# A change to a kernel

A Trainium2 kernel in Tile. Each change is traced through the code before it is run; then its result is given, and at the end why.

## The inputs

From the reference program:

~~~python
kernel_name = 'mk_prb_d1_jaxref_r4_a6d52a'
~~~

The reference program's inputs, by name, type and shape:

~~~text
L0_attn_x: float32 [1, 4096, 256]
L0_attn_Wq: float32 [256, 256]
L0_attn_bq: float32 [256]
L0_attn_Wk: float32 [256, 256]
L0_attn_bk: float32 [256]
L0_attn_Wv: float32 [256, 256]
L0_attn_bv: float32 [256]
L0_attn_Wo: float32 [256, 256]
L0_attn_bo: float32 [256]
L0_attn_gamma: float32 [256]
L0_attn_beta: float32 [256]
L0_attn_W1: float32 [256, 1024]
L0_attn_b1: float32 [1024]
L0_attn_W2: float32 [1024, 256]
L0_attn_b2: float32 [256]
L0_ffn_gate_w: float32 [8, 256]
L0_ffn_gate_b: float32 [8]
L0_ffn_up_w: float32 [8, 816, 256]
L0_ffn_up_b: float32 [8, 816]
L0_ffn_gp_w: float32 [8, 816, 256]
L0_ffn_gp_b: float32 [8, 816]
L0_ffn_down_w: float32 [8, 256, 816]
L0_ffn_down_b: float32 [8, 256]
~~~

## The kernel

This version passes the check below.

~~~python
from contextlib import ExitStack
import concourse.bass as bass
import concourse.tile as tile
from concourse import mybir
from concourse.masks import make_identity
from concourse._compat import with_exitstack
F32 = mybir.dt.float32
F16 = mybir.dt.float16
I32 = mybir.dt.int32
AF = mybir.ActivationFunctionType
ALU = mybir.AluOpType
AX = mybir.AxisListType
ET = mybir.EngineType
PSUM = bass.MemoryType.PSUM
P = 128
S = 4096
D = 256
DC = D // P
H = 8
DH = D // H
WIN = 64
F1 = 1024
FC1 = F1 // P
E = 8
FE = 816
FCE = -(-FE // P)
FP = FCE * P
NT = S // P
G = 512
NG = S // G
TG = G // P
B = 2 * P
TB = B // P
BLOCKS = (2 * S - E) // B + E
MOST = S // B
HALF = BLOCKS * TB
GW, UW, BW = 0, DC * FP, 2 * DC * FP
GU = BW + 2 * FCE
DN = FCE * D + D
HQ = 4
AHEAD = 3
EPS = 1e-5
MASKED = -1e30
LOWEST = -3e38
@with_exitstack
def block_kernel(ctx: ExitStack, tc: tile.TileContext, a: dict, out: bass.AP):
    nc = tc.nc
    right = tc.default_side
    left = bass.opposite_side(right)
    def pool(stack, name, side=left, bufs=1, **kw):
        return stack.enter_context(
            tc.tile_pool(name=name, bufs=bufs, side=side, reuse_waits="tile", **kw)
        )
    const = pool(ctx, "const")
    small = pool(ctx, "small", bufs=2)
    wexp = pool(ctx, "wexp", bufs=2)
    dram = ctx.enter_context(tc.tile_pool(name="dram", bufs=1, space=bass.MemoryType.DRAM))
    psm = ctx.enter_context(tc.tile_pool(name="psm", bufs=7, space=PSUM))
    pso = ctx.enter_context(tc.tile_pool(name="pso", bufs=1, space=PSUM))
    xnd = dram.tile([S, D], F32, tag="xnd", name="xnd")
    x1d = dram.tile([S, D], F32, tag="x1d", name="x1d")
    done = dram.tile([BLOCKS * B, D], F32, tag="done", name="done")
    def rows(table, at, n):
        return table[at * P : (at + n) * P, :].rearrange("(t p) d -> p t d", p=P)
    def bank(name):
        return psm.tile([P, G], F32, tag="bank", name=name)
    def halves(pb):
        return pb.rearrange("p (t n) -> p t n", t=2)
    ident = const.tile([P, P], F32, tag="ident", name="ident")
    make_identity(nc, ident)
    def column(name, n):
        t = const.tile([P, n], F32, tag=name, name=name)
        nc.scalar.dma_start(out=t, in_=a[name])
        return t
    def row(name, n=D, where=const, queue=nc.scalar):
        t = where.tile([P, n], F32, tag=name, name=name)
        queue.dma_start(out=t, in_=a[name].partition_broadcast(P))
        return t
    def matrix(where, name, n, chunks, queue=nc.scalar):
        t = where.tile([P, chunks, n], F32, tag=name, name=name)
        queue.dma_start(out=t, in_=a[name].rearrange("(c p) n -> p c n", p=P))
        return t
    gate_w = matrix(const, "gate_w", P // TG, DC)
    gate_b = row("gate_b", E)
    bq, bk = column("bq", DC), column("bk", DC)
    slot = [const.tile([P, NT], I32, tag=f"slot{k}", name=f"slot{k}") for k in range(2)]
    share = [const.tile([P, NT], F32, tag=f"share{k}", name=f"share{k}") for k in range(2)]
    expert = const.tile([P, BLOCKS], I32, tag="expert", name="expert")
    token = const.tile([P, HALF], I32, tag="token", name="token")
    mv2 = const.tile([P, NT, 2], F32, tag="mv2", name="mv2")
    def bcast(ap, n, at):
        shape = list(ap.shape)
        shape.insert(at, n)
        return ap.unsqueeze(at).to_broadcast(shape)
    def rstd_of(mv, n, name):
        ve = small.tile([P, n], F32, tag=f"ve{n}", name=f"ve_{name}")
        nc.vector.tensor_scalar(ve, mv[:, :, 1], EPS, None, ALU.add)
        y = small.tile([P, n], F32, tag=f"y{n}", name=f"y_{name}")
        nc.scalar.activation(y, ve, AF.Sqrt)
        nc.vector.reciprocal(y, y)
        t = small.tile([P, n], F32, tag=f"t{n}", name=f"t_{name}")
        nc.vector.tensor_tensor(t, y, y, ALU.mult)
        nc.vector.tensor_tensor(t, t, ve, ALU.mult)
        nc.vector.tensor_scalar(t, t, -0.5, 1.5, ALU.mult, ALU.add)
        r = small.tile([P, n], F32, tag=f"r{n}", name=f"r_{name}")
        nc.vector.tensor_tensor(r, y, t, ALU.mult)
        return r
    def moments(mv, x, name):
        st = small.tile([P, 6], F32, tag="st", name=f"st_{name}")
        nc.vector.bn_stats(st, x)
        nc.vector.bn_aggr(mv, st)
    order = ctx.enter_context(ExitStack())
    order.enter_context(tc.manual_schedule(engines={ET.PE}))
    def load_gu(b):
        e = nc.sync.value_load(expert[0:1, b : b + 1], min_val=0, max_val=E - 1)
        w = wexp.tile([P, GU], F32, tag="wg", name=f"wg{b}")
        nc.sync.dma_start(
            out=w, in_=a["gate_up"][bass.ds(e, 1), :, :].rearrange("e p n -> p (e n)")
        )
        return w
    def load_down(b):
        e = nc.sync.value_load(expert[0:1, b : b + 1], min_val=0, max_val=E - 1)
        w = wexp.tile([P, DN], F32, tag="wd", name=f"wd{b}")
        nc.sync.dma_start(out=w, in_=a["down"][bass.ds(e, 1), :, :].rearrange("e p n -> p (e n)"))
        return w
    att = ctx.enter_context(ExitStack())
    wqkv = pool(att, "wqkv", right)
    Wk, Wq = matrix(wqkv, "Wk", D, DC), matrix(wqkv, "Wq", D, DC)
    Wv, Wo = matrix(wqkv, "Wv", D, DC), matrix(wqkv, "Wo", D, DC)
    bv, bo = row("bv", where=wqkv), row("bo", where=wqkv)
    bqs = wqkv.tile([P, DC], F32, tag="bqs", name="bqs")
    nc.vector.tensor_scalar(bqs, bq, float(DH) ** -0.5, None, ALU.mult)
    xnT = wqkv.tile([P, DC, S + 2 * WIN], F32, tag="xnT", name="xnT")
    nc.gpsimd.memset(xnT[:, :, 0:WIN], 0.0)
    nc.gpsimd.memset(xnT[:, :, S + WIN :], 0.0)
    mask = wqkv.tile([P, 4, 2 * P], F32, tag="mask", name="mask")
    nc.gpsimd.memset(mask, 0.0)
    for kind in range(4):
        def keep(base, step, channel, m=mask[:, kind, :]):
            nc.gpsimd.affine_select(
                out=m,
                in_=m,
                compare_op=ALU.is_ge,
                fill=MASKED,
                base=base,
                pattern=[[step, 2 * P]],
                channel_multiplier=channel,
            )
        keep(0, 1, -1)
        keep(2 * WIN, -1, 1)
        if kind == 0:
            keep(-WIN, 1, 0)
        if kind == 3:
            keep(2 * P - WIN - 1, -1, 0)
    kv = pool(att, "kv", right)
    kts, qts, vts = {}, {}, {}
    def project(w, lo, n, name):
        for c in range(DC):
            pb = bank(f"{name}_{c}")
            for k in range(DC):
                nc.tensor.matmul(
                    pb[:, 0:n],
                    w[:, k, c * P : (c + 1) * P],
                    xnT[:, k, lo : lo + n],
                    start=(k == 0),
                    stop=(k == DC - 1),
                )
            yield c, pb
    def keys(g):
        n = G if g < NG else P
        if g < NG:
            kts[g] = kv.tile([P, DC, G + P], F32, tag="kt", name=f"kt{g}", bufs=AHEAD + 1)
        for c, pb in project(Wk, g * G, n, f"k{g}"):
            if g < NG:
                nc.scalar.activation(kts[g][:, c, 0:G], pb, AF.Identity, bias=bk[:, c : c + 1])
            if g > 0:
                nc.scalar.activation(
                    kts[g - 1][:, c, G:], pb[:, 0:P], AF.Identity, bias=bk[:, c : c + 1]
                )
    def queries(g, early):
        qts[g] = kv.tile([P, DC, G], F32, tag="qt", name=f"qt{g}", bufs=AHEAD)
        for c, pb in project(Wq, WIN + g * G, G, f"q{g}"):
            if early:
                nc.scalar.activation(
                    qts[g][:, c, :],
                    pb,
                    AF.Identity,
                    bias=bqs[:, c : c + 1],
                    scale=float(DH) ** -0.5,
                )
            else:
                nc.vector.tensor_scalar(
                    qts[g][:, c, :], pb, bq[:, c : c + 1], float(DH) ** -0.5, ALU.add, ALU.mult
                )
    def values(b, n):
        vt = kv.tile([P, n, D], F32, tag=f"vt{n}", name=f"vt{b}", bufs=8 if n == 2 else 1)
        pb = halves(bank(f"v{b}"))
        for t in range(n):
            for k in range(DC):
                nc.tensor.matmul(
                    pb[:, t, :],
                    xnT[:, k, (b + t) * P : (b + t + 1) * P],
                    Wv[:, k, :],
                    start=(k == 0),
                    stop=(k == DC - 1),
                )
        nc.vector.tensor_tensor(vt, pb[:, 0:n, :], bcast(bv, n, 1), ALU.add)
        for t in range(n):
            vts[b + t] = vt[:, t, :]
    with ExitStack() as early:
        route = pool(early, "route")
        def cube(name):
            return route.tile([P, NT, E], F32, tag=name, name=name)
        def col(name):
            return route.tile([P, NT], F32, tag=name, name=name)
        lg = cube("lg")
        with ExitStack() as ln:
            xin = pool(ln, "xin", bufs=3)
            mvs, xs, xns = {}, {}, {}
            def stats(g):
                xs[g] = xin.tile([P, TG, D], F32, tag="x", name=f"x{g}")
                nc.sync.dma_start(out=xs[g], in_=rows(a["x"], g * TG, TG))
                mvs[g] = small.tile([P, TG, 2], F32, tag="mv", name=f"mv{g}")
                for t in range(TG):
                    moments(mvs[g][:, t, :], xs[g][:, t, :], f"a{g}_{t}")
            def normal(g):
                r = rstd_of(mvs[g], TG, f"a{g}")
                shift = small.tile([P, TG], F32, tag="shift", name=f"shift{g}")
                nc.vector.scalar_tensor_tensor(
                    shift, mvs[g][:, :, 0], -1.0, r, ALU.mult, ALU.mult
                )
                xns[g] = xin.tile([P, TG, D], F32, tag="xn", name=f"xn{g}", bufs=2)
                for t in range(TG):
                    nc.scalar.activation(
                        xns[g][:, t, :],
                        xs[g][:, t, :],
                        AF.Identity,
                        bias=shift[:, t : t + 1],
                        scale=r[:, t : t + 1],
                    )
                nc.sync.dma_start(out=rows(xnd, g * TG, TG), in_=xns[g])
            def turn(g):
                for c in range(DC):
                    pt = bank(f"ptx{g}_{c}")
                    for t in range(TG):
                        nc.tensor.transpose(
                            pt[:, t * P : (t + 1) * P], xns[g][:, t, c * P : (c + 1) * P], ident
                        )
                    to = xnT[:, c, WIN + g * G : WIN + (g + 1) * G]
                    if c % 2:
                        nc.vector.tensor_copy(to, pt)
                    else:
                        nc.scalar.copy(to, pt)
            def logits(g):
                pl = bank(f"pl{g}")
                n = P // TG
                for c in range(DC):
                    for t in range(TG):
                        lo = WIN + g * G + t * P
                        nc.tensor.matmul(
                            pl[t * n : (t + 1) * n, 0:P],
                            gate_w[:, c, :],
                            xnT[:, c, lo : lo + P],
                            start=(c == 0),
                            stop=(c == DC - 1),
                        )
                lt = route.tile([P, P], F32, tag="lt", name=f"lt{g}", bufs=2)
                nc.vector.tensor_copy(lt, pl[:, 0:P])
                nc.tensor.transpose(pl[:, P : 2 * P], lt, ident)
                nc.vector.tensor_tensor(
                    lg[:, g * TG : (g + 1) * TG, :],
                    pl[:, P : 2 * P].rearrange("p (t n) -> p t n", t=TG)[:, :, 0:E],
                    bcast(gate_b, TG, 1),
                    ALU.add,
                )
            between = {
                2: lambda: keys(0),
                3: lambda: queries(0, True),
                4: lambda: (values(0, 1), values(1, 2), values(3, 2)),
                5: lambda: keys(1),
            }
            stats(0)
            for g in range(NG):
                if g + 1 < NG:
                    stats(g + 1)
                normal(g)
                turn(g)
                if g > 0:
                    logits(g - 1)
                between.get(g, lambda: None)()
            logits(NG - 1)
        queries(1, True)
        values(5, 2)
        values(7, 2)
        keys(2)
        idx = route.tile([P, NT, E], F32, tag="idx", name="idx")
        for e in range(E):
            nc.gpsimd.memset(idx[:, :, e : e + 1], float(e - E))
        def wide(t):
            return bcast(t, E, 2)
        m1 = col("m1")
        nc.vector.tensor_reduce(m1, lg, AX.X, ALU.max)
        sc = cube("sc")
        nc.vector.tensor_tensor(sc, lg, wide(m1), ALU.subtract)
        nc.scalar.activation(sc, sc, AF.Exp)
        def largest(name, values, most):
            hot = cube(name)
            nc.vector.tensor_tensor(hot, values, wide(most), ALU.is_equal)
            nc.vector.tensor_tensor(hot, hot, idx, ALU.mult)
            first = col(f"{name}i")
            nc.vector.tensor_reduce(first, hot, AX.X, ALU.min)
            nc.vector.tensor_tensor(hot, idx, wide(first), ALU.is_equal)
            return hot
        hot1 = largest("hot1", lg, m1)
        rest = cube("rest")
        nc.vector.scalar_tensor_tensor(rest, hot1, LOWEST, lg, ALU.mult, ALU.add)
        m2 = col("m2")
        nc.vector.tensor_reduce(m2, rest, AX.X, ALU.max)
        hot2 = largest("hot2", rest, m2)
        both = cube("both")
        nc.vector.tensor_tensor(both, hot1, hot2, ALU.add)
        PAD = NT // 2
        run = [
            route.tile([P, PAD + NT, E], F32, tag=f"run{k}", name=f"run{k}") for k in range(2)
        ]
        for k in range(2):
            nc.gpsimd.memset(run[k][:, 0:PAD, :], 0.0)
        nc.vector.tensor_copy(run[0][:, PAD:, :], both)
        step, at = 1, 0
        while step < NT:
            nc.vector.tensor_tensor(
                run[1 - at][:, PAD:, :],
                run[at][:, PAD:, :],
                run[at][:, PAD - step : PAD + NT - step, :],
                ALU.add,
            )
            step, at = 2 * step, 1 - at
        upto = run[at]
        below = route.tile([P, P], F32, tag="below", name="below")
        ones = route.tile([P, P], F32, tag="ones", name="ones")
        nc.gpsimd.memset(ones, 1.0)
        nc.gpsimd.memset(below, 1.0)
        nc.gpsimd.affine_select(
            out=below,
            in_=below,
            compare_op=ALU.is_gt,
            fill=0.0,
            base=0,
            pattern=[[1, P]],
            channel_multiplier=-1,
        )
        count = bank("count")
        for k, m in enumerate((below, ones)):
            nc.tensor.matmul(
                count[:, k * E : (k + 1) * E], m, upto[:, PAD + NT - 1, :], start=True, stop=True
            )
        queries(2, True)
        values(9, 2)
        values(11, 2)
        edge = route.tile([P, MOST], F32, tag="edge", name="edge")
        for k in range(MOST):
            nc.gpsimd.memset(edge[:, k : k + 1], float(k * B))
        counts = route.tile([P, 2, E], F32, tag="counts", name="counts")
        nc.vector.tensor_copy(counts, count[:, 0 : 2 * E].rearrange("p (k e) -> p k e", k=2))
        more = route.tile([P, E, MOST], F32, tag="more", name="more")
        nc.vector.tensor_tensor(
            more, bcast(counts[:, 1, :], MOST, 2), bcast(edge, E, 1), ALU.is_gt
        )
        ends = [route.tile([P, E + E], F32, tag=f"ends{k}", name=f"ends{k}") for k in range(2)]
        for k in range(2):
            nc.gpsimd.memset(ends[k][:, 0:E], 0.0)
        nc.vector.tensor_reduce(ends[0][:, E:], more, AX.X, ALU.add)
        step, at = 1, 0
        while step < E:
            nc.vector.tensor_tensor(
                ends[1 - at][:, E:],
                ends[at][:, E:],
                ends[at][:, E - step : 2 * E - step],
                ALU.add,
            )
            step, at = 2 * step, 1 - at
        end = ends[at]
        base = route.tile([P, E], F32, tag="base", name="base")
        nc.vector.scalar_tensor_tensor(
            base, end[:, E - 1 : 2 * E - 1], float(B), counts[:, 0, :], ALU.mult, ALU.add
        )
        place = cube("place")
        nc.vector.tensor_tensor(place, upto[:, PAD:, :], both, ALU.subtract)
        nc.vector.tensor_tensor(place, place, bcast(base, NT, 1), ALU.add)
        def counted(name, pattern, base, channel, shape):
            whole = route.tile([P] + shape, I32, tag=f"{name}_i", name=f"{name}_i")
            nc.gpsimd.iota(whole, pattern, base=base, channel_multiplier=channel)
            t = route.tile([P] + shape, F16, tag=name, name=name)
            nc.gpsimd.tensor_copy(t, whole)
            return t
        row_of = counted("row_of", [[1, P]], 0, 0, [P])
        col_of = counted("col_of", [[1, HALF]], 0, 0, [HALF])
        number = counted("number", [[P, NT]], -S // 2, 1, [NT])
        hots = pool(early, "hots", bufs=2)
        found = bank("found")
        QT = NT // 2
        for k, hot in enumerate((hot1, hot2)):
            at_k = cube("at")
            nc.vector.tensor_tensor(at_k, hot, place, ALU.mult)
            slot_f = col("slot_f")
            nc.vector.tensor_reduce(slot_f, at_k, AX.X, ALU.add)
            nc.vector.tensor_copy(slot[k], slot_f)
            part = route.tile([P, 2, NT], I32, tag="part", name=f"part{k}")
            nc.vector.tensor_scalar(part[:, 0, :], slot[k], P - 1, None, ALU.bitwise_and)
            nc.vector.tensor_scalar(part[:, 1, :], slot[k], 7, None, ALU.arith_shift_right)
            part_f = route.tile([P, 2, NT], F16, tag="part_f", name=f"part_f{k}")
            nc.vector.tensor_copy(part_f, part)
            for h in range(2):
                q = slice(h * QT, (h + 1) * QT)
                in_row = hots.tile([P, QT, P], F16, tag="in_row", name=f"in_row{k}_{h}")
                nc.vector.tensor_tensor(
                    in_row, bcast(row_of, QT, 1), bcast(part_f[:, 0, q], P, 2), ALU.is_equal
                )
                in_col = hots.tile([P, QT, HALF], F16, tag="in_col", name=f"in_col{k}_{h}")
                nc.vector.tensor_tensor(
                    in_col, bcast(col_of, QT, 1), bcast(part_f[:, 1, q], HALF, 2), ALU.is_equal
                )
                nc.vector.tensor_tensor(in_col, in_col, bcast(number[:, q], HALF, 2), ALU.mult)
                for i in range(QT):
                    nc.tensor.matmul(
                        found[:, 0:HALF],
                        in_row[:, i, :],
                        in_col[:, i, :],
                        start=(k == 0 and h == 0 and i == 0),
                        stop=(k == 1 and h == 1 and i == QT - 1),
                    )
        nc.vector.tensor_scalar(token, found[:, 0:HALF], float(S // 2), None, ALU.add)
        blocks = route.tile([P, BLOCKS], F32, tag="blocks", name="blocks")
        for k in range(BLOCKS):
            nc.gpsimd.memset(blocks[:, k : k + 1], float(k))
        ended = route.tile([P, BLOCKS, E - 1], F32, tag="ended", name="ended")
        nc.vector.tensor_tensor(
            ended, bcast(blocks, E - 1, 2), bcast(end[:, E : 2 * E - 1], BLOCKS, 1), ALU.is_ge
        )
        expert_f = route.tile([P, BLOCKS], F32, tag="expert_f", name="expert_f")
        nc.vector.tensor_reduce(expert_f, ended, AX.X, ALU.add)
        nc.vector.tensor_copy(expert, expert_f)
        gus = {b: load_gu(b) for b in range(2)}
        downs = {0: load_down(0)}
        z = col("z")
        nc.vector.tensor_reduce(z, sc, AX.X, ALU.add)
        nc.vector.reciprocal(z, z)
        nc.vector.tensor_tensor(sc, sc, wide(z), ALU.mult)
        nc.vector.tensor_tensor(rest, sc, both, ALU.mult)
        tot = col("tot")
        nc.vector.tensor_reduce(tot, rest, AX.X, ALU.add)
        nc.vector.tensor_scalar(tot, tot, 1e-20, None, ALU.add)
        nc.vector.reciprocal(tot, tot)
        nc.vector.tensor_tensor(sc, rest, wide(tot), ALU.mult)
        for k, hot in enumerate((hot1, hot2)):
            of_k = cube("of")
            nc.vector.tensor_tensor(of_k, hot, sc, ALU.mult)
            nc.vector.tensor_reduce(share[k], of_k, AX.X, ALU.add)
    he = pool(ctx, "he", bufs=2)
    sp = pool(att, "sp", right, bufs=2)
    def gather(b):
        x = he.tile([P, TB, D], F32, tag="xs", name=f"xs{b}", bufs=3)
        for t in range(TB):
            i = b * TB + t
            nc.gpsimd.indirect_dma_start(
                out=x[:, t, :],
                out_offset=None,
                in_=xnd,
                in_offset=bass.IndirectOffsetOnAxis(ap=token[:, i : i + 1], axis=0),
            )
        return x
    def turned(b, x):
        pt = halves(bank(f"pts{b}"))
        for c in range(DC):
            for t in range(TB):
                nc.tensor.transpose(
                    pt[:, c, t * P : (t + 1) * P], x[:, t, c * P : (c + 1) * P], ident
                )
        xT = he.tile([P, DC, B], F32, tag="xsT", name=f"xsT{b}")
        nc.vector.tensor_copy(xT, pt)
        return xT
    def glu(b, f, w, xT, hT):
        pb = halves(bank(f"gu{b}_{f}"))
        for k, at in enumerate((GW, UW)):
            for c in range(DC):
                lo = at + c * FP + f * P
                nc.tensor.matmul(
                    pb[:, k, :],
                    w[:, lo : lo + P],
                    xT[:, c, :],
                    start=(c == 0),
                    stop=(c == DC - 1),
                )
        gb, ub = BW + f, BW + FCE + f
        gs = he.tile([P, B], F32, tag="gs", name=f"gs{b}_{f}", bufs=3)
        nc.scalar.activation(gs, pb[:, 0, :], AF.Identity, bias=w[:, gb : gb + 1])
        nc.vector.scalar_tensor_tensor(
            hT[:, f, :], pb[:, 1, :], w[:, ub : ub + 1], gs, ALU.add, ALU.mult
        )
    def silu(hT, lo, hi):
        nc.scalar.activation(hT[:, lo:hi, :], hT[:, lo:hi, :], AF.Silu)
    def down(b, w, hT):
        pd = halves(bank(f"pe{b}"))
        for t in range(TB):
            for f in range(FCE):
                nc.tensor.matmul(
                    pd[:, t, :],
                    hT[:, f, t * P : (t + 1) * P],
                    w[:, f * D : (f + 1) * D],
                    start=(f == 0),
                    stop=(f == FCE - 1),
                )
        y = he.tile([P, TB, D], F32, tag="y", name=f"y{b}")
        nc.vector.tensor_tensor(y, pd, bcast(w[:, FCE * D :], TB, 1), ALU.add)
        nc.sync.dma_start(out=rows(done, b * TB, TB), in_=y)
    def scores(i, hq):
        g = i // TG
        ps = [halves(bank(f"ps{i}_{hq}_{hh}")) for hh in range(HQ)]
        for j in range(2):
            lo = (i + j) % TG * P
            for hh in range(HQ):
                r = slice(hh * DH, (hh + 1) * DH)
                nc.tensor.matmul(
                    ps[hh][:, j, :],
                    qts[g][r, hq, lo : lo + P],
                    kts[g][r, hq, lo : lo + 2 * P],
                    start=True,
                    stop=True,
                )
        kind = 0 if i == 0 else 2 if i == NT - 2 else 1
        pr = sp.tile([P, HQ, 2, 2 * P], F32, tag="pr", name=f"pr{i}_{hq}")
        nm = sp.tile([P, 2, HQ], F32, tag="nm", name=f"nm{i}_{hq}")
        sums = sp.tile([P, 2, HQ], F32, tag="sums", name=f"sums{i}_{hq}")
        for hh in range(HQ):
            for j in range(2):
                nc.vector.tensor_tensor_reduce(
                    out=pr[:, hh, j, :],
                    in0=ps[hh][:, j, :],
                    in1=mask[:, kind + j, :],
                    scale=-1.0,
                    scalar=-LOWEST,
                    op0=ALU.add,
                    op1=ALU.min,
                    accum_out=nm[:, j, hh : hh + 1],
                )
        return pr, nm, sums
    def exps(pr, nm, sums, lo, hi):
        for n in range(lo, hi):
            hh, j = n // 2, n % 2
            nc.scalar.activation(
                pr[:, hh, j, :],
                pr[:, hh, j, :],
                AF.Exp,
                bias=nm[:, j, hh : hh + 1],
                scale=-1.0,
                accum_out=sums[:, j, hh : hh + 1],
            )
    def scale(i, hq, pr, sums):
        rec = sp.tile([P, 2, HQ], F32, tag="rec", name=f"rec{i}_{hq}")
        nc.vector.reciprocal(rec, sums)
        for j in range(2):
            for hh in range(HQ):
                nc.vector.tensor_scalar(
                    pr[:, hh, j, :], pr[:, hh, j, :], rec[:, j, hh : hh + 1], None, ALU.mult
                )
    def flip(i, hq, j, pr):
        prT = []
        for k in range(2):
            pb = bank(f"pT{i}_{hq}_{j}{k}")
            for hh in range(HQ):
                nc.tensor.transpose(
                    pb[:, hh * P : (hh + 1) * P], pr[:, hh, j, k * P : (k + 1) * P], ident
                )
            t = sp.tile([P, G], F32, tag="prT", name=f"prT{i}_{hq}_{j}{k}", bufs=4)
            if k:
                nc.vector.tensor_copy(t, pb)
            else:
                nc.scalar.copy(t, pb)
            prT.append(t)
        return prT
    def weigh(i, hq, j, prT, po):
        for k in range(2):
            for hh in range(HQ):
                h = hq * HQ + hh
                nc.tensor.matmul(
                    po[hh * DH : (hh + 1) * DH, j, hq, :],
                    vts[i + j + k][:, h * DH : (h + 1) * DH],
                    prT[k][:, hh * P : (hh + 1) * P],
                    start=(k == 0),
                    stop=(k == 1),
                )
    def outputs(i, j, po):
        oT = sp.tile([P, DC, P], F32, tag="oT", name=f"oT{i + j}")
        nc.scalar.copy(oT, po[:, j, :, :])
        return oT
    def residual(i):
        res = sp.tile([P, 2, D], F32, tag="res", name=f"res{i}")
        nc.sync.dma_start(out=res, in_=rows(xnd, i, 2))
        nc.gpsimd.tensor_tensor(res, res, bcast(bo, 2, 1), ALU.add)
        return res
    def closing(i, oTs, res):
        pw = halves(bank(f"wo{i}"))
        for j in range(2):
            for c in range(DC):
                nc.tensor.matmul(
                    pw[:, j, :], oTs[j][:, c, :], Wo[:, c, :], start=(c == 0), stop=(c == DC - 1)
                )
        nc.vector.tensor_tensor(res, pw, res, ALU.add)
        for j in range(2):
            moments(mv2[:, i + j, :], res[:, j, :], f"b{i + j}")
        nc.sync.dma_start(out=rows(x1d, i, 2), in_=res)
    def second_norm(g):
        acc = accp.tile([P, TG, D], F32, tag="acc", name=f"acc{g}")
        nc.sync.dma_start(out=acc, in_=rows(a["x"], g * TG, TG))
        nc.gpsimd.tensor_tensor(acc, acc, bcast(b2, TG, 1), ALU.add)
        x2 = accp.tile([P, TG, D], F32, tag="x2", name=f"x2_{g}", bufs=2)
        nc.sync.dma_start(out=x2, in_=rows(x1d, g * TG, TG))
        for t in range(TG):
            i = g * TG + t
            nc.vector.tensor_scalar(
                x2[:, t, :],
                x2[:, t, :],
                mv2[:, i, 0:1],
                r2[:, i : i + 1],
                ALU.subtract,
                ALU.mult,
            )
        nc.vector.tensor_tensor(x2, x2, bcast(gamma, TG, 1), ALU.mult)
        nc.gpsimd.tensor_tensor(x2, x2, bcast(beta, TG, 1), ALU.add)
        nc.gpsimd.tensor_tensor(acc, acc, x2, ALU.add)
        return acc, x2
    def turned2(g, x2):
        x2T = hf.tile([P, DC, G], F32, tag="x2T", name=f"x2T{g}")
        for c in range(DC):
            pt = bank(f"pt2_{g}_{c}")
            for t in range(TG):
                nc.tensor.transpose(
                    pt[:, t * P : (t + 1) * P], x2[:, t, c * P : (c + 1) * P], ident
                )
            nc.vector.tensor_copy(x2T[:, c, :], pt)
        return x2T
    def hidden(g, x2T):
        hT = hf.tile([P, FC1, G], F32, tag="hf", name=f"hf{g}")
        for f in range(FC1):
            ph = bank(f"ph{g}_{f}")
            for c in range(DC):
                nc.tensor.matmul(
                    ph,
                    W1[:, c, f * P : (f + 1) * P],
                    x2T[:, c, :],
                    start=(c == 0),
                    stop=(c == DC - 1),
                )
            nc.scalar.activation(hT[:, f, :], ph, AF.Gelu, bias=b1[:, f : f + 1])
        return hT
    def second(g, acc, hT):
        for t in range(TG):
            i = g * TG + t
            for k in range(2):
                y = got.tile([P, D], F32, tag="got", name=f"got{i}_{k}")
                nc.gpsimd.indirect_dma_start(
                    out=y,
                    out_offset=None,
                    in_=done,
                    in_offset=bass.IndirectOffsetOnAxis(ap=slot[k][:, i : i + 1], axis=0),
                )
                nc.vector.scalar_tensor_tensor(
                    acc[:, t, :], y, share[k][:, i : i + 1], acc[:, t, :], ALU.mult, ALU.add
                )
        for t in range(0, TG, 2):
            pd = halves(bank(f"pd{g}_{t}"))
            for u in range(2):
                for f in range(FC1):
                    nc.tensor.matmul(
                        pd[:, u, :],
                        hT[:, f, (t + u) * P : (t + u + 1) * P],
                        W2[:, f, :],
                        start=(f == 0),
                        stop=(f == FC1 - 1),
                    )
            nc.vector.tensor_tensor(acc[:, t : t + 2, :], pd, acc[:, t : t + 2, :], ALU.add)
            nc.sync.dma_start(out=rows(out, g * TG + t, 2), in_=acc[:, t : t + 2, :])
    xs = {b: gather(b) for b in range(2)}
    res = {0: residual(0)}
    middle = ctx.enter_context(ExitStack())
    middle.enter_context(tc.manual_schedule(engines={ET.Activation, ET.DVE, ET.SP}))
    xT = {0: turned(0, xs[0])}
    hTs, pos, oTs = {}, {}, {}
    x2s = {}
    STEPS = NT
    for b in range(BLOCKS):
        i, hq = b // 2 * 2, b % 2
        attends = b < STEPS
        hTs[b] = he.tile([P, FCE, B], F32, tag="hT", name=f"hT{b}")
        def chunk(f):
            glu(b, f, gus[b], xT[b], hTs[b])
        if b + 2 < BLOCKS:
            xs[b + 2] = gather(b + 2)
        if attends:
            pr, nm, sums = scores(i, hq)
            exps(pr, nm, sums, 0, 3)
        chunk(0)
        if attends:
            exps(pr, nm, sums, 3, 6)
        chunk(1)
        if attends:
            exps(pr, nm, sums, 6, 8)
        if hq == 0 and i - 2 in res:
            closing(i - 2, oTs.pop(i - 2), res.pop(i - 2))
            if i < STEPS:
                res[i] = residual(i)
        if attends:
            scale(i, hq, pr, sums)
        if b == STEPS:
            att.close()
            wf = pool(ctx, "wf", right)
            hf = pool(ctx, "hf", right, bufs=2)
            accp = pool(ctx, "accp", right, bufs=3)
            got = pool(ctx, "got", right, bufs=8)
            W1 = matrix(wf, "W1", F1, DC, nc.sync)
            W2 = matrix(wf, "W2", D, FC1, nc.sync)
            b1 = wf.tile([P, FC1], F32, tag="b1", name="b1")
            nc.sync.dma_start(out=b1, in_=a["b1"])
            gamma, beta, b2 = (row(n, D, wf, nc.sync) for n in ("gamma", "beta", "b2"))
        if b == STEPS + 1:
            r2 = rstd_of(mv2, NT, "b")
            x2s[0] = second_norm(0)
        if b == STEPS + 3:
            x2s[1] = second_norm(1)
        if b > 0:
            down(b - 1, downs.pop(b - 1), hTs.pop(b - 1))
        if b + 1 < BLOCKS:
            downs[b + 1] = load_down(b + 1)
            xT[b + 1] = turned(b + 1, xs.pop(b + 1))
        g = b // TG
        if attends and g + AHEAD <= NG:
            ahead = g + AHEAD
            if b % TG == 0:
                keys(ahead)
            elif ahead < NG and b % TG == 1:
                values(ahead * TG + 1, 2)
            elif ahead < NG and b % TG == 2:
                values(ahead * TG + 3, 2)
            elif ahead < NG:
                queries(ahead, False)
        chunk(2)
        if attends:
            if hq == 0:
                pos[i] = pso.tile([P, 2, DC, P], F32, tag="po", name=f"po{i}")
            prT0 = flip(i, hq, 0, pr)
        chunk(3)
        silu(hTs[b], 0, 2)
        if attends:
            prT1 = flip(i, hq, 1, pr)
        chunk(4)
        if attends:
            weigh(i, hq, 0, prT0, pos[i])
        chunk(5)
        silu(hTs[b], 2, 4)
        if attends:
            weigh(i, hq, 1, prT1, pos[i])
            if hq == 1:
                oTs[i] = [outputs(i, j, pos[i]) for j in range(2)]
        chunk(6)
        silu(hTs[b], 4, FCE - 1)
        silu(hTs[b], FCE - 1, FCE)
        if b + 2 < BLOCKS:
            gus[b + 2] = load_gu(b + 2)
    middle.close()
    b = BLOCKS - 1
    x2T = turned2(0, x2s[0][1])
    down(b, downs.pop(b), hTs.pop(b))
    hf_before = None
    for g in range(NG):
        hT = hidden(g, x2T)
        if g + 1 < NG:
            x2T = turned2(g + 1, x2s[g + 1][1])
        if g > 0:
            second(g - 1, x2s.pop(g - 1)[0], hf_before)
        if g + 2 < NG:
            x2s[g + 2] = second_norm(g + 2)
        hf_before = hT
    second(NG - 1, x2s.pop(NG - 1)[0], hf_before)
def kernel(**inputs):
    import numpy as np
    import concourse.bacc as bacc
    from concourse.bass_utils import run_bass_kernel_spmd
    v = {k.replace("L0_attn_", "").replace("L0_ffn_", ""): np.asarray(x) for k, x in inputs.items()}
    def chunks(b, n):
        b = b.reshape(-1, n)
        b = np.pad(b, ((0, 0), (0, -n % P)))
        return b.reshape(-1, P).T
    def rows(m, n):
        m = np.pad(m, ((0, 0), (0, -m.shape[1] % P), (0, 0)))
        return m.reshape(E, -1, P, n).transpose(0, 2, 1, 3).reshape(E, P, -1)
    gate_up = np.concatenate(
        [
            rows(np.pad(v["gp_w"].transpose(0, 2, 1), ((0, 0), (0, 0), (0, FP - FE))), FP),
            rows(np.pad(v["up_w"].transpose(0, 2, 1), ((0, 0), (0, 0), (0, FP - FE))), FP),
            rows(v["gp_b"][:, :, None], 1),
            rows(v["up_b"][:, :, None], 1),
        ],
        axis=2,
    )
    down = np.concatenate(
        [
            rows(v["down_w"].transpose(0, 2, 1), D),
            np.broadcast_to(v["down_b"][:, None, :], (E, P, D)),
        ],
        axis=2,
    )
    laid = {
        "x": v["x"].reshape(S, D),
        "Wq": v["Wq"],
        "Wk": v["Wk"],
        "Wv": v["Wv"],
        "Wo": v["Wo"],
        "W1": v["W1"],
        "W2": v["W2"],
        "bq": chunks(v["bq"], D),
        "bk": chunks(v["bk"], D),
        "bv": v["bv"],
        "bo": v["bo"],
        "gamma": v["gamma"],
        "beta": v["beta"],
        "b1": chunks(v["b1"], F1),
        "b2": v["b2"],
        "gate_w": np.pad(v["gate_w"].T, ((0, 0), (0, P // TG - E))),
        "gate_b": v["gate_b"],
        "gate_up": gate_up,
        "down": down,
    }
    nc = bacc.Bacc("TRN2", target_bir_lowering=False, num_devices=1)
    arrays, args = {}, {}
    for name, x in laid.items():
        x = np.ascontiguousarray(x)
        arrays[f"in_{name}"] = x
        args[name] = nc.dram_tensor(
            f"in_{name}", x.shape, mybir.dt.from_np(x.dtype), kind="ExternalInput"
        ).ap()
    out = nc.dram_tensor("out_0", (S, D), F32, kind="ExternalOutput").ap()
    with tile.TileContext(nc) as tc:
        block_kernel(tc, args, out)
    r = run_bass_kernel_spmd(nc, [arrays], core_ids=[0])
    return r.results[0]["out_0"].reshape(1, S, D)
~~~

## The check

Each version is built for the chip and then run in the instruction-level simulator with its race detector on. The run must end, and the outputs must be finite and agree with the reference within bounds. A version can fail by a data race, a semaphore race, a deadlock, NaN or inf, wrong values, a read of memory that it has not written, or a refusal by the build. The simulator fills memory that was never written with NaN and refuses most reads of bytes that still belong to an earlier tile. Tile gives a tile its slot at its first write; tiles of one tag take their slots in the order in which the code first writes them, while other ready work may be reordered; a deadlock over slots is found when the kernel is built.

## Change 1, to the kernel above

~~~diff
--- before.py
+++ after.py
@@ -24,7 +24,10 @@
 E = 8
 FE = 816
 FCE = -(-FE // P)
-FP = FCE * P
+REM = FE % P
+REM_UP = P // 2
+FM = FE - REM
+FCM = FM // P
 NT = S // P
 G = 512
 NG = S // G
@@ -34,8 +37,8 @@
 BLOCKS = (2 * S - E) // B + E
 MOST = S // B
 HALF = BLOCKS * TB
-GW, UW, BW = 0, DC * FP, 2 * DC * FP
-GU = BW + 2 * FCE
+GW, UW, RW, BW = 0, DC * FM, 2 * DC * FM, 2 * DC * FM + DC * P
+GU = BW + 2 * FCM + 1
 DN = FCE * D + D
 HQ = 4
 AHEAD = 3
@@ -457,6 +460,9 @@
             nc.vector.tensor_tensor(of_k, hot, sc, ALU.mult)
             nc.vector.tensor_reduce(share[k], of_k, AX.X, ALU.add)
     he = pool(ctx, "he", bufs=2)
+    hTs = [he.tile([P, FCE, B], F32, tag=f"hT{k}", name=f"hT{k}", bufs=1) for k in range(2)]
+    for k in range(2):
+        nc.gpsimd.memset(hTs[k][:, FCM, :], 0.0)
     sp = pool(att, "sp", right, bufs=2)
     def gather(b):
         x = he.tile([P, TB, D], F32, tag="xs", name=f"xs{b}", bufs=3)
@@ -483,7 +489,7 @@
         pb = halves(bank(f"gu{b}_{f}"))
         for k, at in enumerate((GW, UW)):
             for c in range(DC):
-                lo = at + c * FP + f * P
+                lo = at + c * FM + f * P
                 nc.tensor.matmul(
                     pb[:, k, :],
                     w[:, lo : lo + P],
@@ -491,14 +497,27 @@
                     start=(c == 0),
                     stop=(c == DC - 1),
                 )
-        gb, ub = BW + f, BW + FCE + f
+        gb, ub = BW + f, BW + FCM + f
         gs = he.tile([P, B], F32, tag="gs", name=f"gs{b}_{f}", bufs=3)
         nc.scalar.activation(gs, pb[:, 0, :], AF.Identity, bias=w[:, gb : gb + 1])
         nc.vector.scalar_tensor_tensor(
             hT[:, f, :], pb[:, 1, :], w[:, ub : ub + 1], gs, ALU.add, ALU.mult
         )
-    def silu(hT, lo, hi):
-        nc.scalar.activation(hT[:, lo:hi, :], hT[:, lo:hi, :], AF.Silu)
+    def glu_rest(b, w, xT, hT):
+        pb = halves(bank(f"gr{b}"))
+        for c in range(DC):
+            lo = RW + c * P
+            nc.tensor.matmul(
+                pb[:, 0, :], w[:, lo : lo + P], xT[:, c, :], start=(c == 0), stop=(c == DC - 1)
+            )
+        g, u, at = slice(0, REM), slice(REM_UP, REM_UP + REM), BW + 2 * FCM
+        gs = he.tile([P, B], F32, tag="gs", name=f"gr{b}", bufs=3)
+        nc.scalar.activation(gs[u, :], pb[g, 0, :], AF.Identity, bias=w[g, at : at + 1])
+        nc.vector.scalar_tensor_tensor(
+            hT[u, FCM, :], pb[u, 0, :], w[u, at : at + 1], gs[u, :], ALU.add, ALU.mult
+        )
+    def silu(hT, lo, hi, on=slice(0, P)):
+        nc.scalar.activation(hT[on, lo:hi, :], hT[on, lo:hi, :], AF.Silu)
     def down(b, w, hT):
         pd = halves(bank(f"pe{b}"))
         for t in range(TB):
@@ -653,9 +672,9 @@
                 )
             nc.scalar.activation(hT[:, f, :], ph, AF.Gelu, bias=b1[:, f : f + 1])
         return hT
-    def second(g, acc, hT):
-        for t in range(TG):
-            i = g * TG + t
+    def picked(g):
+        ys = []
+        for i in range(g * TG, (g + 1) * TG):
             for k in range(2):
                 y = got.tile([P, D], F32, tag="got", name=f"got{i}_{k}")
                 nc.gpsimd.indirect_dma_start(
@@ -664,9 +683,16 @@
                     in_=done,
                     in_offset=bass.IndirectOffsetOnAxis(ap=slot[k][:, i : i + 1], axis=0),
                 )
-                nc.vector.scalar_tensor_tensor(
-                    acc[:, t, :], y, share[k][:, i : i + 1], acc[:, t, :], ALU.mult, ALU.add
-                )
+                ys.append(y)
+        return ys
+    def combined(g, acc, ys):
+        for n, y in enumerate(ys):
+            t, k = n // 2, n % 2
+            i = g * TG + t
+            nc.vector.scalar_tensor_tensor(
+                acc[:, t, :], y, share[k][:, i : i + 1], acc[:, t, :], ALU.mult, ALU.add
+            )
+    def second(g, acc, hT):
         for t in range(0, TG, 2):
             pd = halves(bank(f"pd{g}_{t}"))
             for u in range(2):
@@ -679,21 +705,23 @@
                         stop=(f == FC1 - 1),
                     )
             nc.vector.tensor_tensor(acc[:, t : t + 2, :], pd, acc[:, t : t + 2, :], ALU.add)
-            nc.sync.dma_start(out=rows(out, g * TG + t, 2), in_=acc[:, t : t + 2, :])
+            yield t
+    def store(g, t, n, acc):
+        nc.sync.dma_start(out=rows(out, g * TG + t, n), in_=acc[:, t : t + n, :])
     xs = {b: gather(b) for b in range(2)}
     res = {0: residual(0)}
     middle = ctx.enter_context(ExitStack())
     middle.enter_context(tc.manual_schedule(engines={ET.Activation, ET.DVE, ET.SP}))
     xT = {0: turned(0, xs[0])}
-    hTs, pos, oTs = {}, {}, {}
+    pos, oTs = {}, {}
     x2s = {}
     STEPS = NT
     for b in range(BLOCKS):
         i, hq = b // 2 * 2, b % 2
         attends = b < STEPS
-        hTs[b] = he.tile([P, FCE, B], F32, tag="hT", name=f"hT{b}")
+        hT = hTs[b % 2]
         def chunk(f):
-            glu(b, f, gus[b], xT[b], hTs[b])
+            glu(b, f, gus[b], xT[b], hT)
         if b + 2 < BLOCKS:
             xs[b + 2] = gather(b + 2)
         if attends:
@@ -728,7 +756,7 @@
         if b == STEPS + 3:
             x2s[1] = second_norm(1)
         if b > 0:
-            down(b - 1, downs.pop(b - 1), hTs.pop(b - 1))
+            down(b - 1, downs.pop(b - 1), hTs[(b - 1) % 2])
         if b + 1 < BLOCKS:
             downs[b + 1] = load_down(b + 1)
             xT[b + 1] = turned(b + 1, xs.pop(b + 1))
@@ -749,38 +777,43 @@
                 pos[i] = pso.tile([P, 2, DC, P], F32, tag="po", name=f"po{i}")
             prT0 = flip(i, hq, 0, pr)
         chunk(3)
-        silu(hTs[b], 0, 2)
+        silu(hT, 0, 2)
         if attends:
             prT1 = flip(i, hq, 1, pr)
         chunk(4)
+        chunk(5)
+        silu(hT, 2, 4)
+        glu_rest(b, gus[b], xT[b], hT)
+        silu(hT, 4, FCM)
+        silu(hT, FCM, FCE, slice(REM_UP, REM_UP + REM))
         if attends:
-            weigh(i, hq, 0, prT0, pos[i])
-        chunk(5)
-        silu(hTs[b], 2, 4)
-        if attends:
-            weigh(i, hq, 1, prT1, pos[i])
+            for j, prT in enumerate((prT0, prT1)):
+                weigh(i, hq, j, prT, pos[i])
             if hq == 1:
                 oTs[i] = [outputs(i, j, pos[i]) for j in range(2)]
-        chunk(6)
-        silu(hTs[b], 4, FCE - 1)
-        silu(hTs[b], FCE - 1, FCE)
         if b + 2 < BLOCKS:
             gus[b + 2] = load_gu(b + 2)
-    middle.close()
     b = BLOCKS - 1
     x2T = turned2(0, x2s[0][1])
-    down(b, downs.pop(b), hTs.pop(b))
-    hf_before = None
+    down(b, downs.pop(b), hTs[b % 2])
+    before = None
     for g in range(NG):
         hT = hidden(g, x2T)
         if g + 1 < NG:
             x2T = turned2(g + 1, x2s[g + 1][1])
-        if g > 0:
-            second(g - 1, x2s.pop(g - 1)[0], hf_before)
         if g + 2 < NG:
             x2s[g + 2] = second_norm(g + 2)
-        hf_before = hT
-    second(NG - 1, x2s.pop(NG - 1)[0], hf_before)
+        if g > 0:
+            acc = x2s.pop(g - 1)[0]
+            list(second(g - 1, acc, before))
+            combined(g - 1, acc, ys)
+            store(g - 1, 0, TG, acc)
+        before = hT
+        ys = picked(g)
+    acc = x2s.pop(NG - 1)[0]
+    combined(NG - 1, acc, ys)
+    for t in second(NG - 1, acc, before):
+        store(NG - 1, t, 2, acc)
 def kernel(**inputs):
     import numpy as np
     import concourse.bacc as bacc
@@ -793,18 +826,28 @@
     def rows(m, n):
         m = np.pad(m, ((0, 0), (0, -m.shape[1] % P), (0, 0)))
         return m.reshape(E, -1, P, n).transpose(0, 2, 1, 3).reshape(E, P, -1)
+    def rest(up, gate):
+        m = np.zeros((E, P, up.shape[-1]), np.float32)
+        m[:, REM_UP : REM_UP + REM] = up[:, FM:]
+        if gate is not None:
+            m[:, :REM] = gate[:, FM:]
+        return m
     gate_up = np.concatenate(
         [
-            rows(np.pad(v["gp_w"].transpose(0, 2, 1), ((0, 0), (0, 0), (0, FP - FE))), FP),
-            rows(np.pad(v["up_w"].transpose(0, 2, 1), ((0, 0), (0, 0), (0, FP - FE))), FP),
-            rows(v["gp_b"][:, :, None], 1),
-            rows(v["up_b"][:, :, None], 1),
+            rows(v["gp_w"][:, :FM].transpose(0, 2, 1), FM),
+            rows(v["up_w"][:, :FM].transpose(0, 2, 1), FM),
+            rows(rest(v["up_w"], v["gp_w"]).transpose(0, 2, 1), P),
+            rows(v["gp_b"][:, :FM, None], 1),
+            rows(v["up_b"][:, :FM, None], 1),
+            rest(v["up_b"][:, :, None], v["gp_b"][:, :, None]),
         ],
         axis=2,
     )
+    down = v["down_w"].transpose(0, 2, 1)
     down = np.concatenate(
         [
-            rows(v["down_w"].transpose(0, 2, 1), D),
+            rows(down[:, :FM], D),
+            rest(down, None),
             np.broadcast_to(v["down_b"][:, None, :], (E, P, D)),
         ],
         axis=2,
~~~

### Trace

1. Diff, in order:
 - Constants: REM = 816 % 128 = 48, REM_UP = 64, FM = 768, FCM = 6, with new column offsets GW, UW, RW, BW and GU for tag `wg`.
 - `hTs` becomes two fixed tiles, tags `hT0` and `hT1`, with chunk 6 zeroed by GpSimd.
 - `glu` uses stride FM. `glu_rest` adds one PSUM bank, one `gs` tile and partition slices 0:48 and 64:112. `silu` gains a partition slice.
 - `second` splits into `picked` (tag `got`), `combined`, generator `second`, and `store`.
 - The middle loop uses `hTs[b % 2]`, drops chunk(6), and moves both `weigh` calls later.
 - The tail drops `middle.close()` and moves `second_norm(g + 2)` ahead of `second(g - 1)`.
 - The host packs gate_up and down anew.

2. Host layout. The gate and up main blocks are DC*FM = 1536 columns each, 3072 in all. The remainder is 2*128 = 256 columns, reaching BW = 3328. Biases add 6 + 6 + 1, so GU = 3341, which equals `BW + 2 * FCM + 1`. `glu_rest` reads `RW + c * P` with RW = 3072, and the bias at 3328 + 12 = 3340, the last column. These agree. The down matrix is 6*256 + 256 + 256 = 2048 = DN, and its f=6 rows are nonzero only at 64:112.

3. Does the remainder chunk feed stale rows to `down`? The f=6 matmul reads all 128 partitions of `hT[:, 6, :]`. Rows 64:112 come from `hT[u, FCM, :]`. Rows 0:64 and 112:128 come from `nc.gpsimd.memset(hTs[k][:, FCM, :], 0.0)`, and no later line writes them. They are zero against zero weights, so that line closes the question.

4. Operands of `glu_rest`. The activation reads PSUM 0:48 with bias `w[g, ...]` at 0:48 and writes `gs` at 64:112. Both starts lie on quadrant boundaries. The Vector instruction has one PSUM tensor (64:112), one SBUF tensor at 64 and a pointer scalar at 64. One PSUM input respects the limit of one given in the Trainium skill's "PSUM — Partial Sum Buffer" page, and the SBUF operands share a quadrant. The matmul writes all 128 rows of `pb[:, 0, :]`, so both reads find written data.

5. Fixed `hTs` reuse. At b=0 the chunks write hT0. At b=1 hT1 is written while `down(0)` reads hT0. At b=2 chunk(0) writes hT0 again, after `down(0)` in code, so a tracked write-after-read applies. The last `down(38, ...)` uses `hTs[0]`, and block 38 wrote hT0. BLOCKS = 8184 // 256 + 8 = 39, so this is consistent. The closure `chunk` reads the current `hT`, which is rebound only once per trip, before use.

6. Moved `weigh`. prT0 and prT1 are four `prT` tiles with bufs=4. The next step's flips come after both `weigh` calls, so four slots suffice. `glu_rest` holds one `bank` slot of seven, and its readers follow immediately. Neither can block.

7. `got` slots: `picked(0)` takes 8 tiles, bufs=8. `combined(0, acc, ys)` at g=1 reads them before `picked(1)` is traced, and `ys` is rebound only after that. At the end `picked(7)` is read by the last `combined`. The order holds.

8. `acc` slots, with the tag from `accp = pool(ctx, "accp", right, bufs=3)`. acc0 is made at b = 33 and acc1 at b = 35. In the tail:
 - g=0: `second_norm(2)` first-writes acc2 in the third slot. No `second` runs.
 - g=1: `hidden(1)` and `turned2(2)`, then `second_norm(3)`, which first-writes acc3 by `nc.sync.dma_start(out=acc, in_=rows(a["x"], g * TG, TG))`.
 Live at that point are acc0, acc1 and acc2. acc0 still awaits `second(0, ...)`, `combined(0, ...)` and `store(0, 0, TG, acc)`, all traced after `second_norm(3)`. acc3 therefore needs acc0's slot.
 In the old order, `second(g - 1)` with its stores stood before `second_norm(g + 2)`, so acc0 had ended by then.

9. Can acc0's remaining users run ahead of the acc3 load? `store` is `nc.sync.dma_start(out=rows(out, ...), in_=acc...)`, on SP, the same queue as the acc3 load. The context is `tc.manual_schedule(engines={ET.Activation, ET.DVE, ET.SP})`, and `middle.close()` is gone, so it covers the whole tail. SP therefore keeps code order: acc3 load, x2_3 load, then store(0). The load waits for a slot that is freed only after store(0), which stands behind it on SP.
 The Vector side closes the same cycle. The `tensor_scalar` on x2_3 waits for the x2_3 load behind acc3's load, and the adds of `second(0)` and `combined(0)` follow that `tensor_scalar` on DVE.

10. Might x2 or another pool release this? x2 has two slots. x2_3 takes x2_1's, freed by `turned2(1)` and the GpSimd add, so x2 is not the obstacle. No printed line enlarges `accp` or frees acc0 earlier. The body of `manual_schedule` is not shown; its name and its engine set are taken as holding code order on those engines.

11. Weighing. The new arithmetic, partition slices and packing hold up. The fault is four `acc` tiles wanted at g=1 from three slots, with the releasing store queued behind the waiting load on SP. It does not depend on data or timing, and the slot search at build should meet it before any simulation. The forecast is a deadlock.

Verdict before the run: it deadlocks (chance of passing: 5 in 100).

### Result

The version deadlocked.

~~~text
DeadlockException: Deadlock detected!
Tile acc3_8830 (needed by I-8831, InstDMACopy from kernel.py::633) is waiting for a slot of tag 'acc' of pool 'accp' (bufs=3); all of that tag's slots are held by acc0_8044, acc1_8280, acc2_8740.
Tile got4_0_8887 (needed by I-8890, InstDMACopy from kernel.py::680) is waiting for a slot of tag 'got' of pool 'got' (bufs=8); all of that tag's slots are held by got0_0_8752, got0_1_8756, got1_0_8760, got1_1_8764, got2_0_8768, got2_1_8772, got3_0_8776, got3_1_8780.
If the tiles on a line above must be live at the same time, raise bufs= for their tag or give some of them another tag.
  line 885, in kernel: with tile.TileContext(nc) as tc:
~~~

## Trying a fix

Step 8 of the trace found this fault: acc3 needs a fourth slot while acc0, acc1 and acc2 hold all three of tag `acc`; step 9 gives the cycle over SP. got4_0 only waits for `combined(0)`, stuck on DVE. A fourth slot keeps the earlier `second_norm`, so `accp` is the place.

~~~diff
--- before.py
+++ after.py
@@ -744,5 +744,5 @@
             wf = pool(ctx, "wf", right)
             hf = pool(ctx, "hf", right, bufs=2)
-            accp = pool(ctx, "accp", right, bufs=3)
+            accp = pool(ctx, "accp", right, bufs=4)
             got = pool(ctx, "got", right, bufs=8)
             W1 = matrix(wf, "W1", F1, DC, nc.sync)
~~~

At each g, `second_norm(g + 2)` meets acc(g-1), acc(g) and acc(g+1) live, and its own tile makes four. Then `combined(0)` runs and frees `got` for `picked(1)`. `x2` keeps two slots and `hf` two, enough in code order. The pool grows by 4 KiB per partition, to about 92 KiB on the right, where the closed attention pools held about 127 KiB. A race or wrong values hidden behind the build failure remain the risk. Chance of passing: 87 in 100.

The patched version passed the check.

The pass confirms that a fourth `acc` slot ends the stop, and that the `got4_0` wait was downstream of it, since `got` kept `bufs=8`. The run was not on a chip. The patch cures the fault for the check; it gives up 4 KiB per partition and none of the change. Tracing `second_norm(g + 2)` after `store` would also fit the counts, untested. The forecast's "At each g" is too wide: at g=0 just acc0 and acc1 are live.

## Why change 1 failed

The rule that decides the case comes from the message: tiles of a tag that must be live together need as many slots. In the kernel before the change, `second(g - 1)` with its stores stood before `second_norm(g + 2)`, so the oldest `acc` tile had ended before the next one was loaded, and three slots were enough.

On a chip. The build stops while the instructions are being ordered, so no program exists and nothing reaches a chip.

The trace in hindsight. The trace's forecast was right. Step 8 decided it by the count of slots, and step 9 closed the cycle through SP and DVE.

Step 7's closing of `got` holds for the code order; the wait of `got4_0` is the downstream effect of the same cycle. Step 9 rested on the unseen body of `manual_schedule`, as step 10 says, and the result agrees with that reading. Whether restoring `middle.close()` alone would avoid the stop is not run. The patched version's pass, with the hunks of steps 2 to 7 unchanged, bears out for the simulator that they hold together; no run tested one of them alone.

To carry over. When a change moves a prefetch that first-writes a tile ahead of the last use of an older tile of the same tag, recount the live tiles against `bufs`. Then check whether an instruction that must run before the slot is released stands, on an engine held in code order, behind the waiting one or behind one that depends on it.
